# Gated state-space block followed by a top-2 expert feed-forward block

A Trainium2 kernel in raw Bass, and a series of changes to it. Each change is traced through the code, then its result is given.

The kernel walks over `NC` chunks of 512 tokens, and each `step` overlaps the feed-forward part of chunk `f` with the state-space part of chunk `a = f + 1`. SP moves `x_in` and the double-buffered `x_mid`; PE does the transposes, and matmuls mostly on float32r high and low parts; ACT does activations and high parts; DVE does taps, scan, residuals and low parts; `pool` does the first normalisation, further low parts and the expert bias. PSUM is eight banks, `turn`, `tok` and `blk`, which successive phases reuse. `w_in`, `w_out` and `w_C` are staged through `gate` and `hid` before the loop. Hand-overs between engines go through counting semaphores, and most wait values in the loop are computed from the chunk index or from `seq`.

## The inputs

The reference program's inputs, by name, type and shape:

~~~text
L0_attn_x: float32 [8, 1024, 256]
L0_attn_w_in: float32 [256, 1024]
L0_attn_conv_w: float32 [512, 1, 4]
L0_attn_conv_b: float32 [512]
L0_attn_w_B: float32 [512, 16]
L0_attn_w_C: float32 [16, 512]
L0_attn_w_out: float32 [512, 256]
L0_ffn_Wr: float32 [256, 8]
L0_ffn_br: float32 [8]
L0_ffn_W1: float32 [8, 256, 256]
L0_ffn_b1: float32 [8, 256]
L0_ffn_W2: float32 [8, 256, 256]
L0_ffn_b2: float32 [8, 256]
~~~

## The kernel

This version passes the check below.

~~~python
from contextlib import ExitStack
import concourse.bass as bass
from concourse import mybir
ALU = mybir.AluOpType
ACT = mybir.ActivationFunctionType
F32 = mybir.dt.float32
F32R = mybir.dt.float32r
U32 = mybir.dt.uint32
P = 128
DECAY, GAIN = 0.9, 0.1
EPS = 1e-5
TOP_K = 2
def build_block(nc, x, w_in, conv_w, conv_b, w_B, w_C, w_out, Wr, br, W1, b1, W2, b2, out):
    B, S, D = x.shape
    DI = w_out.shape[0]
    NST = w_B.shape[1]
    TAPS = conv_w.shape[2]
    E = Wr.shape[1]
    CH = 512
    PER = S // CH
    NC = B * PER
    TT = CH // P
    KD = D // P
    JD = DI // P
    JF = TOP_K * KD
    HALO = TAPS - 1
    REP = P // (2 * NST)
    assert PER == 2 and TT == 4 and KD == 2 and JD == 4 and JF == 4 and NST == 16 and E == 8
    x_t = x.rearrange("b s d -> (b s) d").rearrange("(c n p) d -> c p n d", p=P, n=TT)
    out_t = out.rearrange("b s d -> (b s) d").rearrange("(c n p) d -> c p n d", p=P, n=TT)
    with ExitStack() as ctx:
        def sb(name, shape, dt=F32):
            return ctx.enter_context(nc.sbuf_tensor(name, shape, dt))
        def sem(name):
            return ctx.enter_context(nc.semaphore(name))
        ident = sb("ident", [P, P])
        decay = sb("decay", [P, CH])
        w_in_hi, w_in_lo = sb("w_in_hi", [P, KD, 2 * DI], F32R), sb("w_in_lo", [P, KD, 2 * DI], F32R)
        w_out_hi, w_out_lo = sb("w_out_hi", [P, JD, D], F32R), sb("w_out_lo", [P, JD, D], F32R)
        b_mix = sb("b_mix", [P, JD, P], F32R)
        c_mix = sb("c_mix", [P, DI], F32R)
        wb_raw = sb("wb_raw", [P, JD, NST])
        tap_w = sb("tap_w", [P, JD, TAPS])
        tap_b = sb("tap_b", [P, JD])
        w_router = sb("w_router", [P, KD, E])
        b_router = sb("b_router", [1, E])
        w1_all, w2_all = sb("w1_all", [P, E, KD * D]), sb("w2_all", [P, E, KD * D])
        b1_all = sb("b1_all", [P, E, KD])
        b2_all = sb("b2_all", [P, E, D])
        w1_hi, w1_lo = sb("w1_hi", [P, TOP_K, KD * D], F32R), sb("w1_lo", [P, TOP_K, KD * D], F32R)
        w2_hi, w2_lo = sb("w2_hi", [P, TOP_K, KD * D], F32R), sb("w2_lo", [P, TOP_K, KD * D], F32R)
        b1_sel = sb("b1_sel", [P, TOP_K, KD])
        b2_sum, b2_sel = sb("b2_sum", [P, D]), sb("b2_sel", [P, D])
        scores = sb("scores", [1, E])
        best = sb("best", [1, 8])
        expert = sb("expert", [1, 8], U32)
        x_in = sb("x_in", [P, TT, D])
        x_mid = sb("x_mid", [P, 2, TT, D])
        normed = sb("normed", [P, TT, D])
        stats1_t, stats2_t = sb("stats1_t", [P, TT, 6]), sb("stats2_t", [P, TT, 6])
        mean_var1, mean_var2 = sb("mean_var1", [P, TT, 2]), sb("mean_var2", [P, TT, 2])
        var_eps1, var_eps2 = sb("var_eps1", [P, TT]), sb("var_eps2", [P, TT])
        rstd1, rstd2 = sb("rstd1", [P, TT]), sb("rstd2", [P, TT])
        neg_mean = sb("neg_mean", [P, TT])
        minus_half = sb("minus_half", [P, TT])
        unused = sb("unused", [1, 1])
        xn1_hi, xn1_lo = sb("xn1_hi", [P, KD, CH], F32R), sb("xn1_lo", [P, KD, CH], F32R)
        xn2_hi, xn2_lo = sb("xn2_hi", [P, KD, CH], F32R), sb("xn2_lo", [P, KD, CH], F32R)
        first_tok = sb("first_tok", [P, KD])
        conv = sb("conv", [P, JD, CH + HALO])
        xc_hi, xc_lo = sb("xc_hi", [P, JD, CH], F32R), sb("xc_lo", [P, JD, CH], F32R)
        gate = sb("gate", [P, JD, CH])
        y_hi, y_lo = sb("y_hi", [P, JD, CH], F32R), sb("y_lo", [P, JD, CH], F32R)
        state = sb("state", [P, 2, CH])
        state_mix = sb("state_mix", [P, CH], F32R)
        hid = sb("hid", [P, JF, CH])
        hid_hi, hid_lo = sb("hid_hi", [P, JF, CH], F32R), sb("hid_lo", [P, JF, CH], F32R)
        turn = [ctx.enter_context(nc.psum_tensor(f"turn{k}", [P, CH], F32)) for k in range(KD)]
        tok = [ctx.enter_context(nc.psum_tensor(f"tok{h}", [P, CH], F32)) for h in range(2)]
        blk = [ctx.enter_context(nc.psum_tensor(f"blk{j}", [P, CH], F32)) for j in range(JD)]
        win_loaded = [sem("win_loaded0"), sem("win_loaded1")]
        wout_loaded = sem("wout_loaded")
        taps_loaded = sem("taps_loaded")
        mix_loaded = sem("mix_loaded")
        late_loaded = sem("late_loaded")
        e_loaded = sem("e_loaded")
        x_loaded = sem("x_loaded")
        res_loaded = [sem("res_loaded0"), sem("res_loaded1")]
        consts_set = sem("consts_set")
        w_hi_set = sem("w_hi_set")
        w_lo_set = sem("w_lo_set")
        z_out_lo_set = sem("z_out_lo_set")
        stat1_step, stat2_step = sem("stat1_step"), sem("stat2_step")
        stats1_ready = sem("stats1_ready")
        stats2_ready = sem("stats2_ready")
        rstd1_set, rstd2_set = sem("rstd1_set"), sem("rstd2_set")
        norm1_ready = sem("norm1_ready")
        norm2_ready = sem("norm2_ready")
        turned1, turned2 = sem("turned1"), sem("turned2")
        turned_first = sem("turned_first")
        t1_hi, t1_lo = sem("t1_hi"), sem("t1_lo")
        t2_hi, t2_lo = sem("t2_hi"), sem("t2_lo")
        xp_ready = sem("xp_ready")
        tap_first = sem("tap_first")
        edge_set = sem("edge_set")
        tap_added = sem("tap_added")
        silu_set = sem("silu_set")
        xc_hi_set, xc_lo_set = sem("xc_hi_set"), sem("xc_lo_set")
        z_ready = sem("z_ready")
        gate_set = sem("gate_set")
        u_ready, scanned = sem("u_ready"), sem("scanned")
        h_hi, h_lo = sem("h_hi"), sem("h_lo")
        c_ready = sem("c_ready")
        y_set = sem("y_set")
        y_hi_set, y_lo_set = sem("y_hi_set"), sem("y_lo_set")
        mixed = sem("mixed")
        mid_set = sem("mid_set")
        b2_added = sem("b2_added")
        first_set = sem("first_set")
        scored = sem("scored")
        route_step = sem("route_step")
        w1_hi_set, w1_lo_set = sem("w1_hi_set"), sem("w1_lo_set")
        w2_hi_set, w2_lo_set = sem("w2_hi_set"), sem("w2_lo_set")
        b1_set = sem("b1_set")
        b2_set = sem("b2_set")
        up_ready = sem("up_ready")
        gelu_set = sem("gelu_set")
        g_hi = sem("g_hi")
        g_lo = sem("g_lo")
        down_ready = sem("down_ready")
        done = sem("done")
        stored = [sem("stored0"), sem("stored1")]
        half_turned = sem("half_turned")
        half_t2_hi, half_t2_lo = sem("half_t2_hi"), sem("half_t2_lo")
        half_up = sem("half_up")
        half_gelu, half_g_hi = sem("half_gelu"), sem("half_g_hi")
        half_g_lo = sem("half_g_lo")
        passed = sem("passed")
        raw_in = gate[:].rearrange("p j c -> p (j c)").rearrange("p (k c) -> p k c", k=KD)
        raw_out = hid[:, 0:JD * D // CH, :].rearrange("p h c -> p (h c)").rearrange("p (j c) -> p j c", j=JD)
        raw_c = hid[:, JF - 1, :]
        HT = CH // 2
        def half_cols(h):
            return slice(h * HT, (h + 1) * HT)
        def half_turn(h):
            return turn[h][:].rearrange("p (k t) -> p k t", k=KD)
        def half_blk(h, j):
            return blk[2 * h + j // 2][:, j % 2 * HT:(j % 2 + 1) * HT]
        block = ctx.enter_context(nc.Block())
        def steps(eng, prologue, step, epilogue):
            prologue()
            with eng.Fori(0, NC // 2 - 1) as i:
                step(i * 2, 0, i, True)
                step(i * 2 + 1, 1, i, True)
            step(NC - 2, 0, NC // 2 - 1, False)
            epilogue()
        @block.sync
        def _(sp):
            sp.dma_start(x_in[:], x_t[0]).then_inc(x_loaded, 16)
            z_cols = slice(DI, 2 * DI)
            sp.dma_start(raw_in[:, :, z_cols], w_in[:, z_cols].rearrange("(k p) c -> p k c", p=P)).then_inc(win_loaded[1], 16)
            sp.dma_start(raw_out, w_out.rearrange("(j p) c -> p j c", p=P)).then_inc(wout_loaded, 16)
            sp.wait_ge(norm1_ready, 1)
            sp.dma_start(x_in[:], x_t[1]).then_inc(x_loaded, 16)
            sp.dma_start(x_mid[:, 0], x_t[0]).then_inc(res_loaded[0], 16)
            sp.dma_start(x_mid[:, 1], x_t[1]).then_inc(res_loaded[1], 16)
            sp.dma_start(w_router[:], Wr.rearrange("(k p) e -> p k e", p=P)).then_inc(late_loaded, 16)
            sp.dma_start(b_router[:], br.rearrange("(o e) -> o e", o=1)).then_inc(late_loaded, 16)
            with nc.allow_non_contiguous_dma(reason="a small transposed load, once"):
                sp.dma_start(b1_all[:], b1.rearrange("e (k p) -> p e k", p=P)).then_inc(late_loaded, 16)
            sp.dma_start(w1_all[:].rearrange("p e (k d) -> p e k d", k=KD),
                         W1.rearrange("e (k p) d -> p e k d", p=P)).then_inc(e_loaded, 16)
            sp.dma_start(w2_all[:].rearrange("p e (k d) -> p e k d", k=KD),
                         W2.rearrange("e (k p) d -> p e k d", p=P)).then_inc(e_loaded, 16)
            sp.dma_start(b2_all[:], b2.rearrange("(o e) d -> o e d", o=1).broadcast_to([P, E, D])).then_inc(e_loaded, 16)
            def fetch(c):
                sp.wait_ge(norm1_ready, c)
                sp.dma_start(x_in[:], x_t[c]).then_inc(x_loaded, 16)
            def store(f, q):
                sp.wait_ge(done, f * 2 + 4)
                sp.dma_start(out_t[f], x_mid[:, q]).then_inc(stored[q], 16)
            def refill(c, q, seq):
                sp.wait_ge(stored[q], seq * 16)
                sp.dma_start(x_mid[:, q], x_t[c]).then_inc(res_loaded[q], 16)
            def step(f, q, seq, ahead):
                if ahead:
                    fetch(f + 3)
                store(f, q)
                refill(f + 2, q, seq + 1)
            fetch(2)
            with sp.Fori(0, NC // 2 - 2) as i:
                step(i * 2, 0, i, True)
                step(i * 2 + 1, 1, i, True)
            step(NC - 4, 0, NC // 2 - 2, True)
            step(NC - 3, 1, NC // 2 - 2, False)
            store(NC - 2, 0)
            for h in range(2):
                sp.wait_ge(done, NC * 2 + h + 1)
                sp.dma_start(out_t[NC - 1][:, 2 * h:2 * h + 2, :], x_mid[:, 1, 2 * h:2 * h + 2, :]).then_inc(stored[1], 16)
            sp.wait_ge(stored[0], 16 * (NC // 2))
            sp.wait_ge(stored[1], 16 * (NC // 2 + 1))
        @block.gpsimd
        def _(pool):
            nc.gpsimd.memset(minus_half[:], -0.5).then_inc(consts_set, 1)
            nc.gpsimd.memset(ident[:], 0.0).then_inc(consts_set, 1)
            nc.gpsimd.memset(decay[:], DECAY).then_inc(consts_set, 1)
            pool.wait_ge(consts_set, 3)
            nc.gpsimd.affine_select(out=ident[:], in_=ident[:], compare_op=ALU.not_equal, fill=1.0, base=0,
                                    pattern=[[-1, P]], channel_multiplier=1).then_inc(consts_set, 1)
            pool.wait_ge(consts_set, 4)
            def pow1(c):
                pool.wait_ge(stats1_ready, c + 1)
                nc.gpsimd.tensor_tensor(rstd1[:], var_eps1[:], minus_half[:], ALU.pow).then_inc(rstd1_set, 1)
            def norm1(c):
                pool.wait_ge(rstd1_set, c + 1)
                pool.sem_inc(passed, 1)
                for n in range(TT):
                    ins = nc.gpsimd.tensor_scalar(normed[:, n, :], x_in[:, n, :], neg_mean[:, n:n + 1],
                                                  rstd1[:, n:n + 1], ALU.add, ALU.mult)
                ins.then_inc(norm1_ready, 1)
            def pow2(f, h):
                pool.wait_ge(stats2_ready, f * 2 + h + 1)
                n = slice(2 * h, 2 * h + 2)
                nc.gpsimd.tensor_tensor(rstd2[:, n], var_eps2[:, n], minus_half[:, n], ALU.pow).then_inc(rstd2_set, 1)
            def split_conv(a, js):
                for j in js:
                    pool.wait_ge(xc_hi_set, a * JD + j + 1)
                    nc.gpsimd.tensor_tensor(xc_lo[:, j, :], conv[:, j, 0:CH], xc_hi[:, j, :].bitcast(F32),
                                            ALU.subtract).then_inc(xc_lo_set, 1)
            def choose_w2(seq):
                pool.wait_ge(e_loaded, 48)
                pool.wait_ge(route_step, seq * 3 + 3)
                pool.sem_inc(passed, 1)
                chosen = [nc.gpsimd.value_load(expert[0:1, t:t + 1], min_val=0, max_val=E - 1) for t in range(TOP_K)]
                for t in range(TOP_K):
                    raw = w2_all[:, bass.ds(chosen[t], 1), :].rearrange("p o c -> p (o c)")
                    nc.gpsimd.tensor_copy(w2_hi[:, t, :], raw).then_inc(w2_hi_set, 1)
                    pool.wait_ge(w2_hi_set, seq * TOP_K + t + 1)
                    pool.sem_inc(passed, 1)
                    nc.gpsimd.tensor_tensor(w2_lo[:, t, :], raw, w2_hi[:, t, :].bitcast(F32),
                                            ALU.subtract).then_inc(w2_lo_set, 1)
                return chosen
            def choose_b2(seq, chosen):
                rows = [b2_all[:, bass.ds(e, 1), :].rearrange("p o d -> p (o d)") for e in chosen]
                nc.gpsimd.tensor_tensor(b2_sum[:], rows[0], rows[1], ALU.add).then_inc(b2_set, 1)
                pool.wait_ge(b2_set, seq * 2 + 1)
                pool.sem_inc(passed, 1)
                nc.gpsimd.tensor_scalar(b2_sel[:], b2_sum[:], 1.0 / TOP_K, None, ALU.mult).then_inc(b2_set, 1)
            def split_y(a):
                for j in range(JD):
                    pool.wait_ge(y_hi_set, a * JD + j + 1)
                    nc.gpsimd.tensor_tensor(y_lo[:, j, :], gate[:, j, :], y_hi[:, j, :].bitcast(F32),
                                            ALU.subtract).then_inc(y_lo_set, 1)
            def add_b2(f, q, seq):
                if q == 0:
                    pool.wait_ge(b2_set, seq * 2 + 2)
                pool.wait_ge(norm2_ready, f * 2 + 2)
                for n in range(TT):
                    ins = nc.gpsimd.tensor_tensor(x_mid[:, q, n, :], x_mid[:, q, n, :], b2_sel[:], ALU.add)
                ins.then_inc(b2_added, 1)
            def prologue():
                def weights_lo(dst, src, his):
                    nc.gpsimd.tensor_tensor(dst, src, his.bitcast(F32), ALU.subtract).then_inc(z_out_lo_set, 1)
                pow1(0)
                norm1(0)
                pool.wait_ge(w_hi_set, 2)
                weights_lo(w_in_lo[:, :, DI:], raw_in[:, :, DI:], w_in_hi[:, :, DI:])
                split_conv(0, range(JD))
                pow1(1)
                pool.wait_ge(turned1, KD)
                norm1(1)
                pool.wait_ge(w_hi_set, 5 + REP)
                weights_lo(w_out_lo[:], raw_out, w_out_hi[:])
                split_y(0)
            def step(f, q, seq, more):
                a = f + 1
                split_conv(a, (0, 1))
                pow2(f, 0)
                split_conv(a, (2,))
                pow2(f, 1)
                split_conv(a, (3,))
                if q == 0:
                    chosen = choose_w2(seq)
                else:
                    add_b2(f, q, seq)
                if more:
                    pow1(a + 1)
                    pool.wait_ge(turned2, f * KD + KD)
                    norm1(a + 1)
                if q == 0:
                    choose_b2(seq, chosen)
                    add_b2(f, q, seq)
                if more:
                    split_y(a)
            def epilogue():
                f = NC - 1
                pow2(f, 0)
                pow2(f, 1)
                add_b2(f, 1, None)
            steps(pool, prologue, step, epilogue)
        @block.scalar
        def _(act):
            def hi(dst, src, scale=1.0):
                return nc.scalar.activation(dst, src, ACT.Copy, scale=scale)
            in_cols = [slice(part * DI, (part + 1) * DI) for part in range(2)]
            act.dma_start(raw_in[:, :, in_cols[0]],
                          w_in[:, in_cols[0]].rearrange("(k p) c -> p k c", p=P)).then_inc(win_loaded[0], 16)
            act.dma_start(tap_w[:], conv_w.rearrange("(j p) o t -> p j (o t)", p=P)).then_inc(taps_loaded, 16)
            with nc.allow_non_contiguous_dma(reason="a small transposed load, once"):
                act.dma_start(tap_b[:], conv_b.rearrange("(j p) -> p j", p=P)).then_inc(taps_loaded, 16)
            act.dma_start(wb_raw[:], w_B.rearrange("(j p) s -> p j s", p=P)).then_inc(mix_loaded, 16)
            for r in range(P // NST):
                act.dma_start(raw_c[r * NST:(r + 1) * NST, :], w_C).then_inc(mix_loaded, 16)
            for part, cols in enumerate(in_cols):
                act.wait_ge(win_loaded[part], 16)
                hi(w_in_hi[:, :, cols], raw_in[:, :, cols]).then_inc(w_hi_set, 1)
            def mix_hi():
                act.wait_ge(mix_loaded, 16 * (1 + P // NST))
                hi(state[:, 0, :], raw_c, GAIN).then_inc(w_hi_set, 1)
                for r in range(REP):
                    hi(b_mix[:, :, 2 * r * NST:(2 * r + 1) * NST], wb_raw[:]).then_inc(w_hi_set, 1)
                act.wait_ge(w_hi_set, 3 + REP)
                hi(c_mix[:], state[:, 0, :]).then_inc(w_hi_set, 1)
            def turn1_hi(c):
                for k in range(KD):
                    act.wait_ge(turned1, c * KD + k + 1)
                    hi(xn1_hi[:, k, :], turn[k][:]).then_inc(t1_hi, 1)
            def turn2_hi(f):
                for k in range(KD):
                    act.wait_ge(turned2, f * KD + k + 1)
                    hi(xn2_hi[:, k, :], turn[k][:]).then_inc(t2_hi, 1)
            def first_token(seq):
                act.wait_ge(turned_first, seq + 1)
                for k in range(KD):
                    hi(first_tok[:, k:k + 1], turn[k][:, 0:1]).then_inc(first_set, 1)
            def first_taps(a):
                act.wait_ge(edge_set, a + 1)
                for j in range(JD):
                    act.wait_ge(xp_ready, a * JD + j + 1)
                    nc.scalar.activation(conv[:, j, HALO:HALO + CH], blk[j][:], ACT.Identity, bias=tap_b[:, j:j + 1],
                                         scale=tap_w[:, j, 0:1]).then_inc(tap_first, 1)
            def silu(a, j):
                act.wait_ge(tap_added, a * JD * HALO + (j // 2) * 2 * HALO + 2 * (HALO - 1) + j % 2 + 1)
                nc.scalar.activation(conv[:, j, 0:CH], conv[:, j, 0:CH], ACT.Silu).then_inc(silu_set, 1)
            def silu_hi(a, j):
                act.wait_ge(silu_set, a * JD + j + 1)
                hi(xc_hi[:, j, :], conv[:, j, 0:CH]).then_inc(xc_hi_set, 1)
            def gates(a, j):
                act.wait_ge(z_ready, a * JD + j + 1)
                nc.scalar.activation(gate[:, j, :], blk[j][:], ACT.Silu).then_inc(gate_set, 1)
            def warm(func):
                nc.scalar.activation(unused[:], minus_half[0:1, 0:1], func)
            def choose_w1(t):
                e = nc.scalar.value_load(expert[0:1, t:t + 1], min_val=0, max_val=E - 1)
                hi(w1_hi[:, t, :], w1_all[:, bass.ds(e, 1), :].rearrange("p o c -> p (o c)")).then_inc(w1_hi_set, 1)
            def gelus(f):
                for j in range(JF + 1):
                    if j < JF:
                        act.wait_ge(up_ready, f * JF + j + 1)
                        nc.scalar.activation(hid[:, j, :], blk[j][:], ACT.Gelu,
                                             bias=b1_sel[:, j // KD, j % KD:j % KD + 1]).then_inc(gelu_set, 1)
                    if j > 0:
                        act.wait_ge(gelu_set, f * JF + j)
                        hi(hid_hi[:, j - 1, :], hid[:, j - 1, :]).then_inc(g_hi, 1)
            def state_hi(a, qa):
                act.wait_ge(scanned, a + 1)
                hi(state_mix[:], state[:, qa, :]).then_inc(h_hi, 1)
            def y_his(a):
                for j in range(JD):
                    act.wait_ge(y_set, a * JD + j + 1)
                    hi(y_hi[:, j, :], gate[:, j, :]).then_inc(y_hi_set, 1)
            def prologue():
                turn1_hi(0)
                act.wait_ge(consts_set, 1)
                act.wait_ge(taps_loaded, 32)
                first_taps(0)
                warm(ACT.Silu)
                for j in range(JD):
                    silu(0, j)
                    silu_hi(0, j)
                    if j == 1:
                        mix_hi()
                act.wait_ge(w_lo_set, 1)
                act.wait_ge(z_out_lo_set, 1)
                for j in range(JD):
                    gates(0, j)
                act.wait_ge(wout_loaded, 16)
                hi(w_out_hi[:], raw_out).then_inc(w_hi_set, 1)
                state_hi(0, 0)
                turn1_hi(1)
                y_his(0)
            def step(f, q, seq, more):
                a, qa = f + 1, 1 - q
                first_taps(a)
                silu(a, 0)
                silu(a, 1)
                silu_hi(a, 0)
                silu_hi(a, 1)
                gates(a, 0)
                silu(a, 2)
                silu(a, 3)
                silu_hi(a, 2)
                if q == 0:
                    first_token(seq)
                silu_hi(a, 3)
                gates(a, 1)
                gates(a, 2)
                if q == 0:
                    act.wait_ge(e_loaded, 48)
                    act.wait_ge(route_step, seq * 3 + 3)
                    act.sem_inc(passed, 1)
                    choose_w1(0)
                gates(a, 3)
                turn2_hi(f)
                if q == 0:
                    choose_w1(1)
                warm(ACT.Gelu)
                state_hi(a, qa)
                if q == 0:
                    act.wait_ge(b1_set, seq + 1)
                gelus(f)
                y_his(a)
                if more:
                    turn1_hi(a + 1)
                    warm(ACT.Silu)
            def epilogue():
                def turn2_half(h):
                    act.wait_ge(half_turned, h + 1)
                    hi(xn2_hi[:, :, half_cols(h)], half_turn(h)).then_inc(half_t2_hi, 1)
                def gelu_pair(h, first):
                    for j in (first, first + 1):
                        act.wait_ge(half_up, h * JF + first + 2)
                        nc.scalar.activation(hid[:, j, half_cols(h)], half_blk(h, j), ACT.Gelu,
                                             bias=b1_sel[:, j // KD, j % KD:j % KD + 1]).then_inc(half_gelu, 1)
                    for j in (first, first + 1):
                        act.wait_ge(half_gelu, h * JF + j + 1)
                        hi(hid_hi[:, j, half_cols(h)], hid[:, j, half_cols(h)]).then_inc(half_g_hi, 1)
                turn2_half(0)
                gelu_pair(0, 0)
                turn2_half(1)
                gelu_pair(0, 2)
                gelu_pair(1, 0)
                gelu_pair(1, 2)
            steps(act, prologue, step, epilogue)
        @block.vector
        def _(dve):
            def lo(dst, src, hi):
                return nc.vector.tensor_tensor(dst, src, hi.bitcast(F32), ALU.subtract)
            dve.sem_inc(done, 2)
            def stats1(c):
                dve.wait_ge(x_loaded, c * 16 + 16)
                for n in range(TT):
                    ins = nc.vector.bn_stats(stats1_t[:, n, :], x_in[:, n, :])
                ins.then_inc(stat1_step, 1)
                if not (isinstance(c, int) and c == 0):
                    dve.wait_ge(norm1_ready, c)
                dve.wait_ge(stat1_step, c * 2 + 1)
                dve.sem_inc(passed, 1)
                for n in range(TT):
                    ins = nc.vector.bn_aggr(mean_var1[:, n, :], stats1_t[:, n, :])
                ins.then_inc(stat1_step, 1)
                dve.wait_ge(stat1_step, c * 2 + 2)
                nc.vector.tensor_scalar(neg_mean[:], mean_var1[:, :, 0], -1.0, None, ALU.mult)
                nc.vector.tensor_scalar(var_eps1[:], mean_var1[:, :, 1], EPS, None, ALU.add).then_inc(stats1_ready, 1)
            def residual(f, q, seq, h):
                if h == 0:
                    dve.wait_ge(res_loaded[q], seq * 16 + 16)
                dve.wait_ge(mixed, f * 2 + h + 1)
                rows = x_mid[:, q, 2 * h:2 * h + 2, :].rearrange("p n d -> p (n d)")
                nc.vector.tensor_tensor(rows, tok[h][:], rows, ALU.add).then_inc(mid_set, 1)
            def stats2(f, q, h, between=(None, None)):
                dve.wait_ge(mid_set, f * 2 + h + 1)
                tiles = (2 * h, 2 * h + 1)
                for n in tiles:
                    ins = nc.vector.bn_stats(stats2_t[:, n, :], x_mid[:, q, n, :])
                ins.then_inc(stat2_step, 1)
                if between[0]:
                    between[0]()
                dve.wait_ge(stat2_step, f * 4 + 2 * h + 1)
                dve.sem_inc(passed, 1)
                for n in tiles:
                    ins = nc.vector.bn_aggr(mean_var2[:, n, :], stats2_t[:, n, :])
                ins.then_inc(stat2_step, 1)
                if between[1]:
                    between[1]()
                dve.wait_ge(stat2_step, f * 4 + 2 * h + 2)
                nc.vector.tensor_scalar(var_eps2[:, 2 * h:2 * h + 2], mean_var2[:, 2 * h:2 * h + 2, 1], EPS, None,
                                        ALU.add).then_inc(stats2_ready, 1)
            def norm2(f, q, h):
                dve.wait_ge(rstd2_set, f * 2 + h + 1)
                for n in (2 * h, 2 * h + 1):
                    ins = nc.vector.tensor_scalar(normed[:, n, :], x_mid[:, q, n, :], mean_var2[:, n, 0:1],
                                                  rstd2[:, n:n + 1], ALU.subtract, ALU.mult)
                ins.then_inc(norm2_ready, 1)
            def turn1_lo(c):
                for k in range(KD):
                    dve.wait_ge(t1_hi, c * KD + k + 1)
                    lo(xn1_lo[:, k, :], turn[k][:], xn1_hi[:, k, :]).then_inc(t1_lo, 1)
            def turn2_lo(f):
                for k in range(KD):
                    dve.wait_ge(t2_hi, f * KD + k + 1)
                    lo(xn2_lo[:, k, :], turn[k][:], xn2_hi[:, k, :]).then_inc(t2_lo, 1)
            def tap(a, j, t):
                if t == 1:
                    dve.wait_ge(tap_first, a * JD + j + 1)
                else:
                    dve.wait_ge(tap_added, a * JD * HALO + j // 2 * 2 * HALO + (t - 2) * 2 + j % 2 + 1)
                cols = conv[:, j, HALO - t:HALO - t + CH]
                nc.vector.scalar_tensor_tensor(cols, blk[j][:], tap_w[:, j, t:t + 1], cols, ALU.mult,
                                               ALU.add).then_inc(tap_added, 1)
            def taps(a, pair):
                for t in range(1, TAPS):
                    tap(a, 2 * pair, t)
                    tap(a, 2 * pair + 1, t)
            def hidden_lo(f):
                for j in range(JF):
                    dve.wait_ge(g_hi, f * JF + j + 1)
                    lo(hid_lo[:, j, :], hid[:, j, :], hid_hi[:, j, :]).then_inc(g_lo, 1)
            def edge(c, opens):
                if opens:
                    src = tap_b[:].rearrange("p (j o) -> p j o", o=1).broadcast_to([P, JD, HALO])
                else:
                    src = conv[:, :, CH:CH + HALO]
                if not (isinstance(c, int) and c == 0):
                    dve.wait_ge(xc_lo_set, c * JD)
                nc.vector.tensor_copy(conv[:, :, 0:HALO], src).then_inc(edge_set, 1)
            def scan(a, qa):
                dve.wait_ge(u_ready, a + 1)
                start = 0.0 if qa == 0 else state[:, 0, CH - 1:CH]
                nc.vector.tensor_tensor_scan(state[:, qa, :], decay[:], tok[1][:], start, ALU.mult,
                                             ALU.add).then_inc(scanned, 1)
            def state_lo(a, qa):
                dve.wait_ge(h_hi, a + 1)
                lo(state_mix[P // 2:P, :], state[P // 2:P, qa, :], state_mix[P // 2:P, :]).then_inc(h_lo, 1)
            def ys(a):
                for j in range(JD):
                    dve.wait_ge(c_ready, a * JD + j + 1)
                    nc.vector.tensor_tensor(gate[:, j, :], blk[j][:], gate[:, j, :], ALU.mult).then_inc(y_set, 1)
            def finish(f, q, h):
                dve.wait_ge(down_ready, f * 2 + h + 1)
                dve.wait_ge(b2_added, f + 1)
                rows = x_mid[:, q, 2 * h:2 * h + 2, :].rearrange("p n d -> p (n d)")
                nc.vector.scalar_tensor_tensor(rows, tok[h][:], 1.0 / TOP_K, rows, ALU.mult, ALU.add).then_inc(done, 1)
            def route(seq):
                dve.wait_ge(late_loaded, 48)
                dve.wait_ge(scored, seq + 1)
                nc.vector.tensor_tensor(scores[:], tok[0][0:1, 0:E], b_router[:], ALU.add).then_inc(route_step, 1)
                dve.wait_ge(route_step, seq * 3 + 1)
                dve.sem_inc(passed, 1)
                nc.vector.max(best[:], scores[:]).then_inc(route_step, 1)
                dve.wait_ge(route_step, seq * 3 + 2)
                dve.sem_inc(passed, 1)
                nc.vector.max_index(expert[:], best[:], scores[:]).then_inc(route_step, 1)
            def read_choice(seq, t):
                if t == 0:
                    dve.wait_ge(e_loaded, 48)
                    dve.wait_ge(route_step, seq * 3 + 3)
                    dve.sem_inc(passed, 1)
                return nc.vector.value_load(expert[0:1, t:t + 1], min_val=0, max_val=E - 1)
            def choose_w1(seq, e, t):
                dve.wait_ge(w1_hi_set, seq * TOP_K + t + 1)
                lo(w1_lo[:, t, :], w1_all[:, bass.ds(e, 1), :].rearrange("p o c -> p (o c)"),
                   w1_hi[:, t, :]).then_inc(w1_lo_set, 1)
            def choose_b1(seq, chosen):
                for t, e in enumerate(chosen):
                    ins = nc.vector.tensor_copy(b1_sel[:, t, :], b1_all[:, bass.ds(e, 1), :].rearrange("p o k -> p (o k)"))
                ins.then_inc(b1_set, 1)
            def prologue():
                stats1(0)
                dve.wait_ge(w_hi_set, 1)
                lo(w_in_lo[:, :, 0:DI], raw_in[:, :, 0:DI], w_in_hi[:, :, 0:DI]).then_inc(w_lo_set, 1)
                turn1_lo(0)
                dve.wait_ge(taps_loaded, 32)
                edge(0, True)
                taps(0, 0)
                taps(0, 1)
                stats1(1)
                dve.wait_ge(w_hi_set, 4 + REP)
                for r in range(REP):
                    lo(b_mix[:, :, (2 * r + 1) * NST:(2 * r + 2) * NST], wb_raw[:],
                       b_mix[:, :, 2 * r * NST:(2 * r + 1) * NST]).then_inc(w_lo_set, 1)
                for r in (P // 4, 3 * P // 4):
                    rows = slice(r, r + P // 4)
                    lo(c_mix[rows, :], state[rows, 0, :], c_mix[rows, :]).then_inc(w_lo_set, 1)
                edge(1, False)
                dve.wait_ge(consts_set, 4)
                scan(0, 0)
                state_lo(0, 0)
                turn1_lo(1)
                ys(0)
            def step(f, q, seq, more):
                a, qa = f + 1, 1 - q
                taps(a, 0)
                tap(a, 2, 1)
                tap(a, 3, 1)
                residual(f, q, seq, 0)
                tap(a, 2, 2)
                if q == 0:
                    stats2(f, q, 0, (lambda: tap(a, 3, 2), None))
                    tap(a, 2, 3)
                    norm2(f, q, 0)
                    tap(a, 3, 3)
                else:
                    stats2(f, q, 0, (lambda: tap(a, 3, 2), lambda: tap(a, 2, 3)))
                    tap(a, 3, 3)
                    norm2(f, q, 0)
                residual(f, q, seq, 1)
                stats2(f, q, 1)
                if q == 0:
                    route(seq)
                norm2(f, q, 1)
                if q == 0:
                    first = read_choice(seq, 0)
                    choose_w1(seq, first, 0)
                turn2_lo(f)
                scan(a, qa)
                if q == 0:
                    second = read_choice(seq, 1)
                    choose_w1(seq, second, 1)
                    choose_b1(seq, (first, second))
                state_lo(a, qa)
                if more:
                    edge(a + 1, qa == 1)
                    stats1(a + 1)
                hidden_lo(f)
                ys(a)
                if more:
                    turn1_lo(a + 1)
                finish(f, q, 0)
                if not more:
                    for j in range(JD):
                        dve.wait_ge(y_hi_set, a * JD + j + 1)
                        lo(y_lo[:, j, :], gate[:, j, :], y_hi[:, j, :]).then_inc(y_lo_set, 1)
                finish(f, q, 1)
            def epilogue():
                f = NC - 1
                def turn2_half_lo(h):
                    dve.wait_ge(half_t2_hi, h + 1)
                    lo(xn2_lo[:, :, half_cols(h)], half_turn(h), xn2_hi[:, :, half_cols(h)]).then_inc(half_t2_lo, 1)
                def hidden_half_lo(h, js):
                    for j in js:
                        dve.wait_ge(half_g_hi, h * JF + j + 1)
                        lo(hid_lo[:, j, half_cols(h)], hid[:, j, half_cols(h)],
                           hid_hi[:, j, half_cols(h)]).then_inc(half_g_lo, 1)
                residual(f, 1, NC // 2 - 1, 0)
                stats2(f, 1, 0)
                norm2(f, 1, 0)
                residual(f, 1, NC // 2 - 1, 1)
                stats2(f, 1, 1)
                turn2_half_lo(0)
                norm2(f, 1, 1)
                hidden_half_lo(0, (0, 1))
                turn2_half_lo(1)
                hidden_half_lo(0, (2, 3))
                hidden_half_lo(1, range(JF))
                finish(f, 1, 0)
                finish(f, 1, 1)
            steps(dve, prologue, step, epilogue)
        @block.tensor
        def _(pe):
            mm = nc.tensor.matmul
            def turns(tiles, sem_out):
                for k in range(KD):
                    for t in tiles:
                        ins = nc.tensor.transpose(turn[k][:, t * P:(t + 1) * P], normed[:, t, k * P:(k + 1) * P],
                                                  ident[:])
                    if sem_out is not None:
                        ins.then_inc(sem_out, 1)
                return ins
            def turns1(c):
                pe.wait_ge(norm1_ready, c + 1)
                turns(range(TT), turned1)
            def project(j, whi, wlo, his, los, ready, c, sem_out):
                dst = blk[j][:]
                for k in range(KD):
                    if ready is not None:
                        pe.wait_ge(ready[0], c * KD + k + 1)
                    mm(dst, whi(k), his(k), start=(k == 0), stop=False)
                    mm(dst, wlo(k), his(k), start=False, stop=False)
                for k in range(KD):
                    if ready is not None:
                        pe.wait_ge(ready[1], c * KD + k + 1)
                    ins = mm(dst, whi(k), los(k), start=False, stop=(k == KD - 1))
                ins.then_inc(sem_out, 1)
            def in_proj(a, j, part, sem_out):
                cols = slice(part * DI + j * P, part * DI + (j + 1) * P)
                project(j, lambda k: w_in_hi[:, k, cols], lambda k: w_in_lo[:, k, cols],
                        lambda k: xn1_hi[:, k, :], lambda k: xn1_lo[:, k, :],
                        (t1_hi, t1_lo) if part == 0 and j == 0 else None, a, sem_out)
            def xp(a):
                for j in range(JD):
                    if not (isinstance(a, int) and a == 0):
                        pe.wait_ge(y_set, a * JD - JD + j + 1)
                    in_proj(a, j, 0, xp_ready)
            def z(a, j):
                pe.wait_ge(tap_added, a * JD * HALO + (j // 2) * 2 * HALO + 2 * (HALO - 1) + j % 2 + 1)
                in_proj(a, j, 1, z_ready)
            def up(f, q, seq):
                for j in range(JF):
                    if q == 0 and j % KD == 0:
                        pe.wait_ge(w1_lo_set, seq * TOP_K + j // KD + 1)
                    pe.wait_ge(gate_set, f * JD + JD + j + 1)
                    t, m = j // KD, j % KD
                    project(j, lambda k: w1_hi[:, t, k * D + m * P:k * D + (m + 1) * P],
                            lambda k: w1_lo[:, t, k * D + m * P:k * D + (m + 1) * P],
                            lambda k: xn2_hi[:, k, :], lambda k: xn2_lo[:, k, :],
                            (t2_hi, t2_lo) if j == 0 else None, f, up_ready)
            def tokens(h, j, last, his, los, whi, wlo):
                for n in range(2):
                    rows = slice((2 * h + n) * P, (2 * h + n + 1) * P)
                    dst = tok[h][:, n * D:(n + 1) * D]
                    mm(dst, his[:, j, rows], whi, start=(j == 0 and n == 0), stop=False, skip_group_check=True)
                    mm(dst, his[:, j, rows], wlo, start=False, stop=False, skip_group_check=True)
                    ins = mm(dst, los[:, j, rows], whi, start=False, stop=(last and n == 1), skip_group_check=True)
                return ins
            def down(f, h, js=range(JF)):
                for j in js:
                    if h == 0:
                        pe.wait_ge(g_lo, f * JF + j + 1)
                    t, cols = j // KD, slice(j % KD * D, (j % KD + 1) * D)
                    ins = tokens(h, j, j == JF - 1, hid_hi, hid_lo, w2_hi[:, t, cols], w2_lo[:, t, cols])
                if js[-1] == JF - 1:
                    ins.then_inc(down_ready, 1)
            def out_proj(f, h):
                pe.wait_ge(done, f * 2 + h + 1)
                for j in range(JD):
                    if h == 0:
                        pe.wait_ge(y_lo_set, f * JD + j + 1)
                    ins = tokens(h, j, j == JD - 1, y_hi, y_lo, w_out_hi[:, j, :], w_out_lo[:, j, :])
                ins.then_inc(mixed, 1)
            def state_in_hi(a):
                for j in range(JD):
                    pe.wait_ge(xc_hi_set, a * JD + j + 1)
                    mm(tok[1][:], b_mix[:, j, :], xc_hi[:, j, :], start=(j == 0), stop=False)
            def state_in_lo(a):
                for j in range(JD):
                    pe.wait_ge(xc_lo_set, a * JD + j + 1)
                    ins = mm(tok[1][:], b_mix[:, j, :], xc_lo[:, j, :], start=False, stop=(j == JD - 1))
                ins.then_inc(u_ready, 1)
            def state_out(a, js):
                pe.wait_ge(h_lo, a + 1)
                for j in js:
                    if not (isinstance(a, int) and a == 0):
                        pe.wait_ge(gelu_set, (a - 1) * JF + j + 1)
                    mm(blk[j][:], c_mix[:, j * P:(j + 1) * P], state_mix[:], start=True,
                       stop=True).then_inc(c_ready, 1)
            def prologue():
                pe.wait_ge(consts_set, 4)
                turns1(0)
                pe.wait_ge(w_lo_set, 1)
                xp(0)
                pe.wait_ge(z_out_lo_set, 1)
                for j in range(JD):
                    z(0, j)
                pe.wait_ge(w_lo_set, 3 + REP)
                state_in_hi(0)
                state_in_lo(0)
                turns1(1)
                pe.wait_ge(gate_set, JD)
                state_out(0, range(JD))
                pe.wait_ge(z_out_lo_set, 2)
                pe.wait_ge(late_loaded, 48)
            def step(f, q, seq, more):
                a = f + 1
                xp(a)
                out_proj(f, 0)
                out_proj(f, 1)
                z(a, 0)
                z(a, 1)
                if q == 1:
                    z(a, 2)
                pe.wait_ge(norm2_ready, f * 2 + 1)
                ins = turns(range(2), None)
                if q == 0:
                    ins.then_inc(turned_first, 1)
                    z(a, 2)
                    pe.wait_ge(first_set, seq * KD + KD)
                    for k in range(KD):
                        ins = mm(tok[0][0:1, 0:E], first_tok[:, k:k + 1], w_router[:, k, :], start=(k == 0),
                                 stop=(k == KD - 1))
                    ins.then_inc(scored, 1)
                z(a, 3)
                pe.wait_ge(mid_set, f * 2 + 2)
                state_in_hi(a)
                pe.wait_ge(norm2_ready, f * 2 + 2)
                turns(range(2, TT), turned2)
                state_in_lo(a)
                up(f, q, seq)
                state_out(a, range(JD - 1))
                if q == 0:
                    pe.wait_ge(w2_lo_set, seq * TOP_K + TOP_K)
                down(f, 0, (0,))
                state_out(a, (JD - 1,))
                down(f, 0, range(1, JF))
                if more:
                    turns1(a + 1)
                down(f, 1)
            def epilogue():
                f = NC - 1
                out_proj(f, 0)
                out_proj(f, 1)
                pe.wait_ge(y_set, NC * JD)
                for h in range(2):
                    pe.wait_ge(norm2_ready, f * 2 + h + 1)
                    for k in range(KD):
                        for t in range(2):
                            ins = nc.tensor.transpose(half_turn(h)[:, k, t * P:(t + 1) * P],
                                                      normed[:, 2 * h + t, k * P:(k + 1) * P], ident[:])
                    ins.then_inc(half_turned, 1)
                    pe.wait_ge(half_t2_hi, h + 1)
                    for j in range(JF):
                        t, dst, cols = j // KD, half_blk(h, j), half_cols(h)
                        his = [w1_hi[:, t, k * D + j % KD * P:k * D + (j % KD + 1) * P] for k in range(KD)]
                        los = [w1_lo[:, t, k * D + j % KD * P:k * D + (j % KD + 1) * P] for k in range(KD)]
                        for k in range(KD):
                            mm(dst, his[k], xn2_hi[:, k, cols], start=(k == 0), stop=False)
                            mm(dst, los[k], xn2_hi[:, k, cols], start=False, stop=False)
                        pe.wait_ge(half_t2_lo, h + 1)
                        for k in range(KD):
                            ins = mm(dst, his[k], xn2_lo[:, k, cols], start=False, stop=(k == KD - 1))
                        ins.then_inc(half_up, 1)
                for h in range(2):
                    for j in range(JF):
                        pe.wait_ge(half_g_lo, h * JF + j + 1)
                        t, cols = j // KD, slice(j % KD * D, (j % KD + 1) * D)
                        ins = tokens(h, j, j == JF - 1, hid_hi, hid_lo, w2_hi[:, t, cols], w2_lo[:, t, cols])
                    ins.then_inc(down_ready, 1)
            steps(pe, prologue, step, epilogue)
_INS = ["L0_attn_x", "L0_attn_w_in", "L0_attn_conv_w", "L0_attn_conv_b", "L0_attn_w_B", "L0_attn_w_C",
        "L0_attn_w_out", "L0_ffn_Wr", "L0_ffn_br", "L0_ffn_W1", "L0_ffn_b1", "L0_ffn_W2", "L0_ffn_b2"]
def kernel(**inputs):
    import numpy as _np
    import concourse.bacc as _bacc
    from concourse import mybir as _mybir
    from concourse.bass_utils import run_bass_kernel_spmd as _run
    nc = _bacc.Bacc("TRN2", target_bir_lowering=False, num_devices=1)
    arrays, args = {}, []
    for name in _INS:
        a = _np.ascontiguousarray(inputs[name])
        arrays[f"in_{name}"] = a
        args.append(nc.dram_tensor(f"in_{name}", a.shape, _mybir.dt.from_np(a.dtype), kind="ExternalInput").ap())
    shape = inputs["L0_attn_x"].shape
    args.append(nc.dram_tensor("out_0", shape, F32, kind="ExternalOutput").ap())
    build_block(nc, *args)
    r = _run(nc, [arrays], core_ids=[0])
    return r.results[0]["out_0"]
~~~

## The check

Each version is built for the chip and then run in the instruction-level simulator with its race detector on. The run must end, and the outputs must be finite and agree with the reference within bounds. A version can fail by a data race (a PSUM bank conflict among them), a semaphore race, a deadlock, NaN or inf, wrong values, a read of memory that it has not written, or a refusal by the build. The simulator fills memory that was never written with NaN and refuses most reads of bytes that still belong to an earlier tile.

## Change 1, to the kernel above

~~~diff
--- before.py
+++ after.py
@@ -371,6 +371,7 @@
                     hi(y_hi[:, j, :], gate[:, j, :]).then_inc(y_hi_set, 1)
             def prologue():
                 turn1_hi(0)
+                mix_hi()
                 act.wait_ge(consts_set, 1)
                 act.wait_ge(taps_loaded, 32)
                 first_taps(0)
@@ -378,8 +379,6 @@
                 for j in range(JD):
                     silu(0, j)
                     silu_hi(0, j)
-                    if j == 1:
-                        mix_hi()
                 act.wait_ge(w_lo_set, 1)
                 act.wait_ge(z_out_lo_set, 1)
                 for j in range(JD):
@@ -572,9 +571,6 @@
                 turn1_lo(0)
                 dve.wait_ge(taps_loaded, 32)
                 edge(0, True)
-                taps(0, 0)
-                taps(0, 1)
-                stats1(1)
                 dve.wait_ge(w_hi_set, 4 + REP)
                 for r in range(REP):
                     lo(b_mix[:, :, (2 * r + 1) * NST:(2 * r + 2) * NST], wb_raw[:],
@@ -582,6 +578,9 @@
                 for r in (P // 4, 3 * P // 4):
                     rows = slice(r, r + P // 4)
                     lo(c_mix[rows, :], state[rows, 0, :], c_mix[rows, :]).then_inc(w_lo_set, 1)
+                taps(0, 0)
+                taps(0, 1)
+                stats1(1)
                 edge(1, False)
                 dve.wait_ge(consts_set, 4)
                 scan(0, 0)
@@ -800,25 +799,33 @@
                 out_proj(f, 0)
                 out_proj(f, 1)
                 pe.wait_ge(y_set, NC * JD)
-                for h in range(2):
+                def turn_half(h):
                     pe.wait_ge(norm2_ready, f * 2 + h + 1)
                     for k in range(KD):
                         for t in range(2):
                             ins = nc.tensor.transpose(half_turn(h)[:, k, t * P:(t + 1) * P],
                                                       normed[:, 2 * h + t, k * P:(k + 1) * P], ident[:])
                     ins.then_inc(half_turned, 1)
+                def up_half(h, j):
+                    t, dst, cols = j // KD, half_blk(h, j), half_cols(h)
+                    his = [w1_hi[:, t, k * D + j % KD * P:k * D + (j % KD + 1) * P] for k in range(KD)]
+                    los = [w1_lo[:, t, k * D + j % KD * P:k * D + (j % KD + 1) * P] for k in range(KD)]
                     pe.wait_ge(half_t2_hi, h + 1)
-                    for j in range(JF):
-                        t, dst, cols = j // KD, half_blk(h, j), half_cols(h)
-                        his = [w1_hi[:, t, k * D + j % KD * P:k * D + (j % KD + 1) * P] for k in range(KD)]
-                        los = [w1_lo[:, t, k * D + j % KD * P:k * D + (j % KD + 1) * P] for k in range(KD)]
-                        for k in range(KD):
-                            mm(dst, his[k], xn2_hi[:, k, cols], start=(k == 0), stop=False)
-                            mm(dst, los[k], xn2_hi[:, k, cols], start=False, stop=False)
-                        pe.wait_ge(half_t2_lo, h + 1)
-                        for k in range(KD):
-                            ins = mm(dst, his[k], xn2_lo[:, k, cols], start=False, stop=(k == KD - 1))
-                        ins.then_inc(half_up, 1)
+                    for k in range(KD):
+                        mm(dst, his[k], xn2_hi[:, k, cols], start=(k == 0), stop=False)
+                        mm(dst, los[k], xn2_hi[:, k, cols], start=False, stop=False)
+                    pe.wait_ge(half_t2_lo, h + 1)
+                    for k in range(KD):
+                        ins = mm(dst, his[k], xn2_lo[:, k, cols], start=False, stop=(k == KD - 1))
+                    ins.then_inc(half_up, 1)
+                turn_half(0)
+                up_half(0, 0)
+                up_half(0, 1)
+                turn_half(1)
+                up_half(0, 2)
+                up_half(0, 3)
+                for j in range(JF):
+                    up_half(1, j)
                 for h in range(2):
                     for j in range(JF):
                         pe.wait_ge(half_g_lo, h * JF + j + 1)
~~~

The change moves `mix_hi` and the DVE subtractions into `b_mix` and `c_mix` earlier in the prologues, and issues the second half's transposes between `up_half(0, 1)` and `up_half(0, 2)`. Two things are to be checked: whether every prologue wait on `w_hi_set`, `w_lo_set` and `edge_set` can be met in the new order, and whether the `half_turned`, `half_t2_hi` and `half_up` counts match the waits of their readers.

In `mix_hi` ACT takes `w_hi_set` from 2 to 3 with `state`, to 7 with four `b_mix` copies, waits for `3 + REP` = 7, and writes `c_mix` as 8; `w_out_hi` is 9, the `5 + REP` of `pool`. Its only outside wait is `mix_loaded`, for DMAs ACT already issued. DVE runs `edge(0, True)` before `dve.wait_ge(w_hi_set, 4 + REP)`, so `first_taps(0)` gets its `edge_set`, and the wait needs nothing later on ACT. Six subtractions raise `w_lo_set` from 1 to 7, the `3 + REP` of PE. `edge(1, False)` still follows the taps.

`turn_half(0)` and `turn_half(1)` raise `half_turned` to 1 and 2, as `turn2_half` asks. `up_half` raises `half_up` to 4 for half 0 and to 8 for half 1, and `gelu_pair` waits for 2, 4, 6 and 8 in that order. `turn_half(1)` needs the second `norm2`, which on DVE follows `stats2(f, 1, 1)`, fed by `out_proj`, and `turn2_half_lo(0)`, served by `turn_half(0)`. It writes bank `turn[1]`, while half 0 is read from `turn[0]`. No wait points forward.

Verdict: it passes the check.

Result: the version passed the check.

## Change 2, to the kernel above

~~~diff
--- before.py
+++ after.py
@@ -194,11 +194,9 @@
             step(NC - 4, 0, NC // 2 - 2, True)
             step(NC - 3, 1, NC // 2 - 2, False)
             store(NC - 2, 0)
-            for h in range(2):
-                sp.wait_ge(done, NC * 2 + h + 1)
-                sp.dma_start(out_t[NC - 1][:, 2 * h:2 * h + 2, :], x_mid[:, 1, 2 * h:2 * h + 2, :]).then_inc(stored[1], 16)
-            sp.wait_ge(stored[0], 16 * (NC // 2))
-            sp.wait_ge(stored[1], 16 * (NC // 2 + 1))
+            store(NC - 1, 1)
+            for q in range(2):
+                sp.wait_ge(stored[q], 16 * (NC // 2))
         @block.gpsimd
         def _(pool):
             nc.gpsimd.memset(minus_half[:], -0.5).then_inc(consts_set, 1)
~~~

The change replaces the two half-chunk stores of the last chunk by one `store(NC - 1, 1)` and lowers the final wait on `stored[1]` to `16 * (NC // 2)`. Two things are to be checked: whether `done` reaches the count `store` waits for only after both last `finish` calls, and whether the final `stored` counts equal the total that all stores of each buffer add.

`dve.sem_inc(done, 2)` gives `done` a start of 2, and `finish` adds 1 for each half of each of the `NC` chunks, so the total of the run is `2 * NC + 2`. `store(NC - 1, 1)` waits for `f * 2 + 4`, which with `f = NC - 1` is the same `2 * NC + 2`. The wait ends only when every `finish` has completed, the two of the last chunk included. Those calls wait for `b2_added` and are the last writers of `x_mid[:, 1]`; the last `refill` of that buffer loaded chunk `NC - 1` itself.

SP stores chunks 0 to `NC - 3` in its `step` calls, then `NC - 2` and `NC - 1`. Even chunks use `stored[0]` and odd ones `stored[1]`, so each receives `NC // 2` stores of 16. The last `refill` of buffer 1 waits for `(NC // 2 - 1) * 16`, which chunks 1 to `NC - 3` supply. The final loop waits for `16 * (NC // 2)` on both, the full total of each, so all stores have landed.

Verdict: it passes the check.

Result: the version passed the check.

## Change 3, on top of change 1

~~~diff
--- before.py
+++ after.py
@@ -371,7 +371,6 @@
                     hi(y_hi[:, j, :], gate[:, j, :]).then_inc(y_hi_set, 1)
             def prologue():
                 turn1_hi(0)
-                mix_hi()
                 act.wait_ge(consts_set, 1)
                 act.wait_ge(taps_loaded, 32)
                 first_taps(0)
~~~

The change removes the call of `mix_hi` that stands before `first_taps` in the ACT prologue. Two things are to be checked: whether the remaining increments of `w_hi_set` let the DVE wait for `4 + REP` and the `pool` wait for `5 + REP` end, and whether `b_mix`, `c_mix` and `state[:, 0, :]` are written before anything reads them.

`w_hi_set` is raised by the two `w_in_hi` copies at the head of ACT, by `mix_hi`, and by `hi(w_out_hi[:], raw_out)`. With no call of `mix_hi` left, the whole run offers 3 increments. `REP` is 128 // 32 = 4, so DVE asks for 8 and `pool` for 9. In the version it starts from, the DVE wait stands after `edge(0, True)` and before `taps(0, 0)`, so DVE stops there and `tap_added` stays 0.

ACT passes `first_taps(0)` and then stops in `silu(0, 0)`, which needs `tap_added` at `2 * (HALO - 1) + 1`. The `w_out_hi` copy lies behind it, so `w_hi_set` stays at 2. PE finishes `xp(0)` and stops in `z(0, 0)` on the same count. `pool` stops in `split_conv` on `xc_hi_set` 1, which `silu_hi(0, 0)` would raise after that `silu`. DVE waits for ACT and ACT waits for DVE: a deadlock.

`b_mix`, `c_mix` and `state[:, 0, :]` also lose the ACT writes that DVE subtracts from, but those subtractions stand behind the same wait and are never reached.

Verdict: it deadlocks.

Result: the version deadlocked.

~~~text
DeadlockException: Deadlock detected!
simulate(): machine quiescent with 65 timeline(s) still parked — deadlock:
  core 0 I-1679: parked on DeviceAcquire { device: Engine { engine: PE, component: WAIT_STAGE }, role: OTHER, parts: DeviceParts { mask: 65535, mode: 0 } }
  core 0 I-1679: parked on SemWait { wait: SyncWait { sync_type: semaphore, id: 132, ant_name: Some("tap_added"), wait_mode: sem_ge_imm, wait_value: Some(5), wait_reg: None }, receive_overhead_ns: 29 }
  core 0 I-167: parked on SemWait { wait: SyncWait { sync_type: semaphore, id: 134, ant_name: Some("xc_hi_set"), wait_mode: sem_ge_imm, wait_value: Some(1), wait_reg: None }, receive_overhead_ns: 35 }
  core 0 I-1680: parked on DeviceAcquire { device: Engine { engine: PE, component: WAIT_STAGE }, role: OTHER, parts: DeviceParts { mask: 65535, mode: 0 } }
[cut]
~~~
